# A change to a kernel

A Trainium2 kernel in Tile for eight cores. Each change is traced through the code before it is run; then its result is given, and at the end why.

## The inputs

From the reference program:

~~~python
kernel_name = 'mk_vit_tower_postln_d1_tok_img256_r4_0890c2'
~~~

The reference program's inputs, by name, type and shape, before any split over the cores:

~~~text
x: bfloat16 [128, 64, 64, 64]
L0_tok_ln_q_w: bfloat16 [64]
L0_tok_ln_q_b: bfloat16 [64]
L0_tok_Wq: bfloat16 [64, 64]
L0_tok_ln_kv_w: bfloat16 [64]
L0_tok_ln_kv_b: bfloat16 [64]
L0_tok_Wkv: bfloat16 [128, 64]
L0_tok_proj_w: bfloat16 [64, 64]
L0_tok_proj_b: bfloat16 [64]
L0_attn_w_qkv: bfloat16 [64, 192]
L0_attn_w_proj: bfloat16 [64, 64]
L0_attn_b_proj: bfloat16 [64]
L0_attn_slopes: bfloat16 [8]
L0_ffn_router_w: bfloat16 [8, 64]
L0_ffn_w1: bfloat16 [8, 64, 64]
L0_ffn_b1: bfloat16 [8, 64]
L0_ffn_w2: bfloat16 [8, 64, 64]
L0_ffn_b2: bfloat16 [8, 64]
~~~

## The kernel

This version passes the check below. Lines that stand in the diff are not repeated here, as marked.

~~~python
import concourse.bass as bass
import concourse.tile as tile
from concourse import mybir
F32 = mybir.dt.float32
BF = mybir.dt.bfloat16
AF = mybir.ActivationFunctionType
OP = mybir.AluOpType
AX = mybir.AxisListType
NPAIR = 8
EPS = 1e-5
def input_shard_spec():
    return {"x": (("core_a", "core_b", "hbm"), None, None, None)}
def kernel(tc, ins, outs):
    nc = tc.nc
    V, S, G, T, SY = nc.vector, nc.scalar, nc.gpsimd, nc.tensor, nc.sync
    x = ins["x"]
    out = outs[0]
    from contextlib import ExitStack
    with ExitStack() as es:
        cst = es.enter_context(tc.tile_pool(name="cst", bufs=1))
        xp = es.enter_context(tc.tile_pool(name="xp", bufs=4))
# ... lines 22 to 35 stand in the diff
        G.memset(idf[:], 0.0)
        G.affine_select(out=idf[:], in_=idf[:], compare_op=OP.not_equal, fill=1.0, base=0,
                        pattern=[[-1, 128]], channel_multiplier=1)
        idb = C([128, 128], BF, "idb")
        V.tensor_copy(idb[:], idf[:])
        onesbd = C([128, 128], BF, "onesbd")
        G.memset(onesbd[:], 0.0)
        G.memset(onesbd[0:64, 0:64], 1.0 / 64)
        G.memset(onesbd[64:128, 64:128], 1.0 / 64)
        cbd = C([128, 128], F32, "cbd")
        V.tensor_sub(cbd[:], idf[:], onesbd[:])
        cbd_b = C([128, 128], BF, "cbd_b")
        V.tensor_copy(cbd_b[:], cbd[:])
        cbd2_b = C([128, 128], BF, "cbd2_b")
        V.tensor_scalar_mul(cbd2_b[:], cbd[:], 2.0)
        poolw = C([128, 128], BF, "poolw")
        V.tensor_scalar_mul(poolw[:], idf[:], 1.0 / 16)
        cdup = C([64, 128], F32, "cdup")
        V.tensor_copy(cdup[:, 0:64], cbd[0:64, 0:64])
        V.tensor_copy(cdup[:, 64:128], cbd[0:64, 0:64])
        hm16 = C([128, 16], F32, "hm16")
        G.memset(hm16[:], 1.0)
        G.affine_select(out=hm16[:], in_=hm16[:], compare_op=OP.is_ge, fill=0.0, base=0,
                        pattern=[[-8, 16]], channel_multiplier=1)
        G.affine_select(out=hm16[:], in_=hm16[:], compare_op=OP.is_ge, fill=0.0, base=7,
                        pattern=[[8, 16]], channel_multiplier=-1)
        hm8 = C([128, 8], F32, "hm8")
        V.tensor_add(hm8[:], hm16[:, 0:8], hm16[:, 8:16])
        hsw = C([128, 2, 32], BF, "hsw")
        G.memset(hsw[:], 0.0)
        stw = C([128, 2, 32], BF, "stw")
        G.memset(stw[:], 0.0)
        for hf in range(2):
            V.tensor_copy(hsw[:, hf, 16 * hf:16 * hf + 16], hm16[:])
            G.memset(stw[0:64, hf, 16 * hf:16 * hf + 8], 1.0 / 64)
            G.memset(stw[64:128, hf, 16 * hf + 8:16 * hf + 16], 1.0 / 64)
        hbd = C([128, 128], F32, "hbd")
        V.tensor_copy(hbd[:].rearrange("p (a d) -> p a d", d=8), hm16[:].unsqueeze(2).to_broadcast([128, 16, 8]))
        def load(ap, shape, name, eng=None):
            t = C(shape, BF, name)
            (eng or S).dma_start(out=t[:], in_=ap)
            return t
        names = ["L0_tok_ln_q_w", "L0_tok_ln_q_b", "L0_tok_ln_kv_w", "L0_tok_ln_kv_b", "L0_tok_proj_b", "L0_attn_b_proj"]
        vecs = C([128, 6], BF, "vecs")
        b1raw = C([128, 4], BF, "b1raw")
        with nc.allow_non_contiguous_dma(reason="tiny vectors"):
            for i, nm in enumerate(names):
                for d in range(2):
                    S.dma_start(out=vecs[64 * d:64 * d + 64, i:i + 1], in_=ins[nm].rearrange("(p o) -> p o", o=1))
            S.dma_start(out=b1raw[:], in_=ins["L0_ffn_b1"].rearrange("(a b) f -> (b f) a", b=2))
        vf = C([128, 6], F32, "vf")
        V.tensor_copy(vf[:], vecs[:])
        b1 = C([128, 4], F32, "b1")
        V.tensor_copy(b1[:], b1raw[:])
        lnqw, lnqb, lnkw, lnkb, projb, bproj = [vf[:, i:i + 1] for i in range(6)]
        wkv = load(ins["L0_tok_Wkv"][:, :], [128, 64], "wkv")
        wq = load(ins["L0_tok_Wq"][:, :], [64, 64], "wq")
        prj = load(ins["L0_tok_proj_w"][:, :], [64, 64], "prj")
        wqkv = load(ins["L0_attn_w_qkv"][:, :], [64, 192], "wqkv")
        wpj = load(ins["L0_attn_w_proj"][:, :], [64, 64], "wpj")
        rw = load(ins["L0_ffn_router_w"][:, :], [8, 64], "rw")
        w1r = C([128, 8, 64], BF, "w1r")
        for d in range(2):
            S.dma_start(out=w1r[64 * d:64 * d + 64, :, :], in_=ins["L0_ffn_w1"].rearrange("e c f -> c e f"))
        w2r = C([128, 4, 64], BF, "w2r")
        S.dma_start(out=w2r[:], in_=ins["L0_ffn_w2"].rearrange("(a b) f c -> (b f) a c", b=2))
        b2r = load(ins["L0_ffn_b2"][:, :], [8, 64], "b2r")
        slop = C([128, 8], BF, "slop")
        S.dma_start(out=slop[:], in_=ins["L0_attn_slopes"].rearrange("(o h) -> o h", o=1).to_broadcast([128, 8]))
        nsl = C([128, 8], F32, "nsl")
        V.tensor_scalar_mul(nsl[:], slop[:], -1.0)
        def transpose_sb(src, rows, cols, name, dup=1):
            p = psA.tile([128, 128], BF, name="a", tag="a")
            T.transpose(p[0:cols, 0:rows], src, idb[0:rows, 0:rows])
            t = C([cols, dup * rows], F32, name)
            for d in range(dup):
                V.tensor_copy(t[:, d * rows:(d + 1) * rows], p[0:cols, 0:rows])
            return t
        def blockdiag(dst, ps, c0):
            G.memset(dst, 0.0)
            V.tensor_copy(dst[0:64, 0:64], ps[0:64, c0:c0 + 64])
            V.tensor_copy(dst[64:128, 64:128], ps[64:128, c0:c0 + 64])
        wkvT = transpose_sb(wkv[:], 128, 64, "wkvT")
        wkvTs = C([64, 128], F32, "wkvTs")
        V.tensor_scalar_mul(wkvTs[:], wkvT[:], lnkw[0:64])
        p = pa()
        T.matmul(p[:, 0:128], lhsT=cdup[:], rhs=wkvTs[:], start=True, stop=True)
        wk_bd = C([128, 128], BF, "wk_bd")
        blockdiag(wk_bd[:], p, 0)
        wv_bd = C([128, 128], BF, "wv_bd")
        G.memset(wv_bd[:], 0.0)
        wvv = wv_bd[:].rearrange("p (d i h) -> p i h d", i=2, h=8)
        for d in range(2):
            V.tensor_copy(wvv[64 * d:64 * d + 64, d, :, :], p[64 * d:64 * d + 64, 64:128].rearrange("p (h d) -> p h d", d=8))
        wqT = transpose_sb(wq[:], 64, 64, "wqT", dup=2)
        wqTs = C([64, 64], F32, "wqTs")
        V.tensor_scalar(wqTs[:], wqT[:, 0:64], lnqw[0:64], 0.125, op0=OP.mult, op1=OP.mult)
        p = pa()
        T.matmul(p[:, 0:64], lhsT=cdup[:], rhs=wqTs[:], start=True, stop=True)
        wq_bd = C([128, 128], BF, "wq_bd")
        blockdiag(wq_bd[:], p, 0)
        p = pa()
        T.matmul(p[:, 0:1], lhsT=wqT[:], rhs=lnqb[0:64], start=True, stop=True)
        bq = C([128, 1], F32, "bq")
        V.tensor_scalar_mul(bq[:], p[:, 0:1], 0.125)
        prjT = transpose_sb(prj[:], 64, 64, "prjT", dup=2)
        perm = C([64, 128], F32, "perm")
        V.tensor_copy(perm[:].rearrange("p (d i h) -> p i h d", i=2, h=8),
                      idf[0:64, 0:64].rearrange("p (h d) -> p h d", d=8).unsqueeze(1).to_broadcast([64, 2, 8, 8]))
        imk = C([128, 2], F32, "imk")
        for d in range(2):
            V.tensor_reduce(out=imk[:, d:d + 1], in_=hm16[:].rearrange("p (a i) -> p i a", i=2)[:, d, :], axis=AX.X, op=OP.add)
        prj_bd = C([128, 128], BF, "prj_bd")
        p = pa()
        idup = C([64, 128], F32, "idup")
        V.tensor_copy(idup[:, 0:64], idf[0:64, 0:64])
        V.tensor_copy(idup[:, 64:128], idf[0:64, 0:64])
        T.matmul(p[:, 0:64], lhsT=perm[:], rhs=prjT[:, 0:64], start=True, stop=True)
        for d in range(2):
            V.tensor_scalar_mul(prj_bd[:, 64 * d:64 * d + 64], p[:, 0:64], imk[:, d:d + 1])
        p = pa()
        wvTd = C([64, 128], F32, "wvTd")
        V.tensor_copy(wvTd[:, 0:64], wkvT[:, 64:128])
        V.tensor_copy(wvTd[:, 64:128], wkvT[:, 64:128])
        T.matmul(p[:, 0:1], lhsT=wvTd[:], rhs=lnkb[0:64], start=True, stop=True)
        bv = C([128, 1], F32, "bv")
        V.tensor_copy(bv[:], p[:, 0:1])
        p = pa()
        T.matmul(p[:, 0:1], lhsT=prjT[:], rhs=bv[0:64], start=True, stop=True)
        cprj = C([128, 1], F32, "cprj")
        V.tensor_add(cprj[:], p[:, 0:1], projb)
        wf = C([64, 192], F32, "wf")
        V.tensor_copy(wf[:], wqkv[:])
        lq_bd = C([128, 128], BF, "lq_bd")
        lk_bd = C([128, 128], BF, "lk_bd")
        lkv_bd = C([128, 256], BF, "lkv_bd")
        p = pa()
        T.matmul(p[:, 0:192], lhsT=idup[:], rhs=wf[:], start=True, stop=True)
        blockdiag(lq_bd[:], p, 0)
        blockdiag(lk_bd[:], p, 64)
        V.tensor_copy(lkv_bd[:, 0:128], lk_bd[:])
        blockdiag(lkv_bd[:, 128:256], p, 128)
        lqh = C([128, 8, 128], BF, "lqh")
        hcol = C([128, 8, 128], BF, "hcol")
        G.memset(hcol[:], 1.0)
# ... lines 181 to 187 stand in the diff
        wpc = C([128, 64], F32, "wpc")
        V.tensor_copy(wpc[:], p[:, 0:64])
        wpc_bd = C([128, 128], BF, "wpc_bd")
# ... lines 191 to 203 stand in the diff
        G.iota(jm[64:128], pattern=[[0, 1]], base=0, channel_multiplier=1, allow_small_or_imprecise_dtypes=True)
        irow = C([128, 64], F32, "irow")
        G.iota(irow[:], pattern=[[1, 64]], base=0, channel_multiplier=0, allow_small_or_imprecise_dtypes=True)
        dif = C([128, 64], F32, "dif")
        V.tensor_scalar(dif[:], irow[:], jm[:], 0.0, op0=OP.subtract, op1=OP.max)
        lm = C([128, 8, 64], F32, "lm")
        for h in range(8):
            S.activation(lm[:, h, :], dif[:], AF.Exp, scale=nsl[:, h:h + 1])
        V.tensor_scalar_mul(lm[:], lm[:], SC)
        for d in range(2):
            G.affine_select(out=lm[64 * d:64 * d + 64], in_=lm[64 * d:64 * d + 64], compare_op=OP.is_ge, fill=0.0, base=0,
                            pattern=[[0, 8], [1, 64]], channel_multiplier=-1)
        nslp = C([128, 1], F32, "nslp")
        ntmp = C([128, 8], F32, "ntmp")
        V.tensor_mul(ntmp[:], nsl[:], hm8[:])
        V.tensor_reduce(out=nslp[:], in_=ntmp[:], axis=AX.X, op=OP.add)
        qdt = C([128, 64], F32, "qdt")
        S.activation(qdt[:], irow[:], AF.Exp, scale=nslp[:])
        V.tensor_scalar_mul(qdt[:], qdt[:], SC)
        icol = C([128, 4], F32, "icol")
        for k, b0 in enumerate((64, 128, 192, 64)):
            G.iota(icol[:, k:k + 1], pattern=[[0, 1]], base=b0, channel_multiplier=-1, allow_small_or_imprecise_dtypes=True)
        V.tensor_scalar_max(icol[:], icol[:], 0.0)
        kdt = C([128, 4, 8], F32, "kdt")
        for k in range(4):
            S.activation(kdt[:, k, :], nsl[:], AF.Exp, scale=icol[:, k:k + 1])
        G.memset(kdt[64:128, 0, :], 0.0)
        G.memset(kdt[64:128, 3, :], 0.0)
        kdf = C([128, 4, 16, 8], F32, "kdf")
        for d in range(2):
            V.tensor_copy(kdf[:, :, 8 * d:8 * d + 8, :], kdt[:].unsqueeze(3).to_broadcast([128, 4, 8, 8]))
        w1p = C([128, 2, 4, 128], BF, "w1p")
        G.memset(w1p[:], 0.0)
        for d in range(2):
            V.tensor_copy(w1p[64 * d:64 * d + 64, d, :, :], w1r[64 * d:64 * d + 64].rearrange("p (a b) f -> p a (b f)", b=2))
        w2c = C([128, 4, 64], BF, "w2c")
        for a in range(4):
            p = psA.tile([128, 128], BF, name="a", tag="a")
            T.transpose(p[0:64, :], w2r[:, a, :], idb[:])
            w2T = C([64, 128], F32, "w2T%d" % a)
            V.tensor_copy(w2T[:], p[0:64, :])
            p2 = pa()
            T.matmul(p2[:, 0:64], lhsT=w2T[:], rhs=cdup[:, 0:64], start=True, stop=True)
            V.tensor_copy(w2c[:, a, :], p2[:, 0:64])
        rwT = transpose_sb(rw[:], 8, 64, "rwT")
        p = pa()
        T.matmul(p[:, 0:8], lhsT=idup[:], rhs=rwT[:], start=True, stop=True)
        rw_bd = C([128, 16], BF, "rw_bd")
        G.memset(rw_bd[:], 0.0)
        V.tensor_copy(rw_bd[0:64, 0:8], p[0:64, 0:8])
        V.tensor_copy(rw_bd[64:128, 8:16], p[64:128, 0:8])
        b2T = transpose_sb(b2r[:], 8, 64, "b2T")
        b2Td = C([64, 2, 16], F32, "b2Td")
        V.memset(b2Td[:], 0.0)
        V.tensor_copy(b2Td[:, 0, 0:8], b2T[:])
        V.tensor_copy(b2Td[:, 1, 8:16], b2T[:])
        b2c = C([16, 2, 64], BF, "b2c")
        for d in range(2):
            p = pa()
            T.matmul(p[0:16, 0:64], lhsT=b2Td[:, d, :], rhs=cdup[:, 0:64], start=True, stop=True)
            V.tensor_copy(b2c[:, d, :], p[0:16, 0:64])
# ... lines 265 to 304 stand in the diff
            qrs = wk.tile([128, 256], F32, name="qrs", bufs=1)
            rsqrt(qrs[:], qvp[:, 0:256], qrs[:])
            qn = wk.tile([128, 256], F32, name="qn", bufs=1)
# ... lines 308 to 355 stand in the diff
            G.tensor_mul(aw[:], er[:], rs[:].unsqueeze(1).to_broadcast([128, 16, 32]))
            awd = dr.tile([128, 512], BF, name="awd")
# ... lines 358 to 376 stand in the diff
            hf = wk.tile([128, 256], F32, name="hf", bufs=1)
            V.tensor_add(hf[:], h_ps[:, 0:256], pool_f[:])
            hhi = wk.tile([128, 256], BF, name="hhi")
# ... lines 380 to 386 stand in the diff
            lk = wk.tile([128, 256], BF, name="lk")
# ... lines 388 to 394 stand in the diff
            vtk = wk.tile([128, 2, 128], BF, name="vtk")
            S.copy(vtk[:], kv_ps[:].rearrange("p (c k) -> p c k", c=2)[:, :, 128:256])
            kdc = wk.tile([128, 4, 128], BF, name="kdc")
# ... lines 398 to 438 stand in the diff
                                 rhs=qbd[r0:r0 + 64, :, b0:b0 + 64], start=True, stop=True)
                    pm = ch.tile([128, 8, 64], BF, name="pm")
# ... lines 441 to 474 stand in the diff
            lg = wk.tile([128, 8, 8], F32, name="lg")
            V.tensor_copy(lg[:].rearrange("p a b -> p (a b)"), lg_ps[:, 0:64])
            m8 = wk.tile([128, 8, 8], F32, name="m8")
            for a in range(8):
                V.max(out=m8[:, a, :], in_=lg[:, a, :])
            sel = wk.tile([128, 8, 8], F32, name="sel")
# ... lines 481 to 487 stand in the diff
            V.tensor_reduce(out=z[:], in_=le[:], axis=AX.X, op=OP.add)
            lt = wk.tile([128, 8, 8], F32, name="lt")
            V.tensor_mul(lt[:], le[:], sel[:])
            den = wk.tile([128, 8], F32, name="den")
            V.tensor_reduce(out=den[:], in_=lt[:], axis=AX.X, op=OP.add)
            V.scalar_tensor_tensor(den[:], in0=z[:], scalar=1e-12, in1=den[:], op0=OP.mult, op1=OP.max)
            V.reciprocal(den[:], den[:])
# ... lines 495 to 501 stand in the diff
            ctd = dr.tile([16, 512], BF, name="ctd")
            SY.dma_start(out=ctd[:], in_=ct[:].rearrange("p k q -> p (k q)"))
            cb = wk.tile([128, 4, 2, 512], BF, name="cb", bufs=1)
            srcv = ctd[:].rearrange("(i a b) n -> b a i n", i=2, a=4)
# ... lines 506 to 584 stand in the diff
~~~

## The check

Each version is built for the chip and then run in the instruction-level simulator with its race detector on. The run must end, and the outputs must be finite and agree with the reference within bounds. A version can fail by a data race, a semaphore race, a deadlock, NaN or inf, wrong values, a read of memory that it has not written, or a refusal by the build. The simulator fills memory that was never written with NaN and refuses most reads of bytes that still belong to an earlier tile. Tile gives a tile its slot at its first write; tiles of one tag take their slots in the order in which the code first writes them, while other ready work may be reordered; a deadlock over slots is found when the kernel is built.

## Change 1, to the kernel above

~~~diff
--- before.py
+++ after.py
@@ -22,14 +22,16 @@
         wk = es.enter_context(tc.tile_pool(name="wk", bufs=2))
         ch = es.enter_context(tc.tile_pool(name="ch", bufs=4))
         dr = es.enter_context(tc.tile_pool(name="dr", bufs=2, space=bass.MemoryType.DRAM))
-        psA = es.enter_context(tc.tile_pool(name="psA", bufs=3, space=bass.MemoryType.PSUM))
-        psB = es.enter_context(tc.tile_pool(name="psB", bufs=2, space=bass.MemoryType.PSUM))
-        psH = es.enter_context(tc.tile_pool(name="psH", bufs=1, space=bass.MemoryType.PSUM))
+        psA = es.enter_context(tc.tile_pool(name="psA", bufs=2, space=bass.MemoryType.PSUM))
+        psD = es.enter_context(tc.tile_pool(name="psD", bufs=2, space=bass.MemoryType.PSUM))
+        psS = es.enter_context(tc.tile_pool(name="psS", bufs=1, space=bass.MemoryType.PSUM))
+        psL = es.enter_context(tc.tile_pool(name="psL", bufs=1, space=bass.MemoryType.PSUM))
         psY = es.enter_context(tc.tile_pool(name="psY", bufs=1, space=bass.MemoryType.PSUM))
+        psO = es.enter_context(tc.tile_pool(name="psO", bufs=1, space=bass.MemoryType.PSUM))
         def pa(name="a", dt=F32, n=512):
             return psA.tile([128, n], dt, name=name, tag="a")
-        def pb(name="b"):
-            return psB.tile([128, 512], F32, name=name, tag="b")
+        def pd(name="d"):
+            return psD.tile([128, 512], F32, name=name, tag="d")
         def C(shape, dt, name):
             return cst.tile(shape, dt, name=name)
         idf = C([128, 128], F32, "idf")
@@ -181,7 +183,6 @@
         for pat, bs, in (([[-1, 8], [0, 2], [1, 8], [0, 8]], 0),):
             G.affine_select(out=hcol[:], in_=hcol[:], compare_op=OP.is_equal, fill=0.0, base=bs, pattern=pat, channel_multiplier=0)
         V.tensor_mul(lqh[:], lq_bd[:].unsqueeze(1).to_broadcast([128, 8, 128]), hcol[:])
-        wvT = transpose_sb(wqkv[:, 128:192], 64, 64, "lwvT", dup=2)
         wpjT = transpose_sb(wpj[:], 64, 64, "wpjT", dup=2)
         p = pa()
         T.matmul(p[:, 0:64], lhsT=wpjT[:], rhs=cdup[:, 0:64], start=True, stop=True)
@@ -191,13 +192,6 @@
         G.memset(wpc_bd[:], 0.0)
         for d in range(2):
             V.tensor_copy(wpc_bd[64 * d:64 * d + 64, 64 * d:64 * d + 64], wpc[64 * d:64 * d + 64, :])
-        wpm = C([64, 8, 64], F32, "wpm")
-        for h in range(8):
-            V.tensor_scalar_mul(wpm[:, h, :], wpc[0:64, :], hm8[0:64, h:h + 1])
-        p = pa()
-        T.matmul(p[:], lhsT=wvT[:], rhs=wpm[:].rearrange("p a b -> p (a b)"), start=True, stop=True)
-        mp = C([128, 512], BF, "mp")
-        V.tensor_copy(mp[:], p[:])
         SC = 8.0 ** -0.5
         jm = C([128, 1], F32, "jm")
         G.iota(jm[0:64], pattern=[[0, 1]], base=0, channel_multiplier=1, allow_small_or_imprecise_dtypes=True)
@@ -265,40 +259,69 @@
         epsc = C([128, 1], F32, "epsc")
         V.memset(epsc[:], EPS)
         LNEXP = "natural_log_exp_and_others"
-        xts, sqs, abcs, hps, h2s, cbs = {}, {}, {}, {}, {}, {}
+        st = {}
         def rsqrt(out_, in_, tmp, scale=1.0):
             S.activation(tmp, in_, AF.Ln, bias=epsc[:], scale=scale)
             S.activation(out_, tmp, AF.Exp, scale=-0.5)
         def XV(t):
             return t[:].rearrange("p (ph i pw j) -> p i j ph pw", ph=16, i=4, pw=16, j=4)
+        def load_x(pr):
+            xt = xp.tile([128, 4096], BF, name="xt", tag="xt")
+            sq = xp.tile([128, 4096], BF, name="sq", tag="sq", bufs=2)
+            src = x[2 * pr:2 * pr + 2].rearrange("b c h w -> (b c) (h w)")
+            np_ = 4 if pr == 0 else 1
+            for k in range(np_):
+                w = 4096 // np_
+                SY.dma_start(out=xt[:, w * k:w * k + w], in_=src[:, w * k:w * k + w])
+            st[pr] = dict(xt=xt, sq=sq)
         def gL(pr):
-            xt = xp.tile([128, 4096], BF, name="xt", tag="xt", bufs=3)
-            SY.dma_start(out=xt[:], in_=x[2 * pr:2 * pr + 2].rearrange("b c h w -> (b c) (h w)"))
-            sq = xp.tile([128, 4096], BF, name="sq", tag="sq", bufs=2)
-            xts[pr], sqs[pr] = xt, sq
+            yield 0.0
+            load_x(pr)
             for k in range(4):
+                yield 0.1 + 0.08 * k
                 sl = slice(1024 * k, 1024 * k + 1024)
-                G.tensor_mul(sq[:, sl], xt[:, sl], xt[:, sl])
-                yield
-        def chunkmm(dst, lhsT, src, j, first=True, last=True):
+                xt, sq = st[pr]["xt"], st[pr]["sq"]
+                (V if pr == 0 and k % 2 else G).tensor_mul(sq[:, sl], xt[:, sl], xt[:, sl])
+        def chunkmm(dst, lhsT, src, j):
             for i in range(4):
                 T.matmul(dst[:, i * 128:(i + 1) * 128], lhsT=lhsT, rhs=src[:, i, :, 2 * j:2 * j + 2, :],
-                         start=(first and i == 0), stop=(last and i == 3), skip_group_check=True)
-        def gA(pr):
-            xv, sv = XV(xts[pr]), XV(sqs[pr])
+                         start=(i == 0), stop=(i == 3), skip_group_check=True)
+        def gA1(pr):
+            yield 0.05
+            d = st[pr]
+            xv, sv = XV(d["xt"]), XV(d["sq"])
             pl = pa("pl")
             for n in range(16):
                 T.matmul(pl[:, 0:256], lhsT=poolw[:], rhs=xv[:, n // 4, n % 4, :, :], start=(n == 0), stop=(n == 15), skip_group_check=True)
-            pool_f = wk.tile([128, 256], F32, name="pool_f")
-            S.activation(pool_f[:], pl[:, 0:256], AF.Identity, bias=cprj[:])
             pool_b = wk.tile([128, 256], BF, name="pool_b")
             S.copy(pool_b[:], pl[:, 0:256])
-            hps[pr] = pool_f
-            yield
+            pool_f = wk.tile([128, 256], F32, name="pool_f", bufs=3)
+            S.activation(pool_f[:], pl[:, 0:256], AF.Identity, bias=cprj[:])
+            d["pool_f"] = pool_f
+            yield 0.15
             qst = pa("qst")
             T.matmul(qst[:, 0:256], lhsT=cbd_b[:], rhs=pool_b[:], start=True, stop=True)
             qsq = wk.tile([128, 256], BF, name="qsq")
             S.activation(qsq[:], qst[:, 0:256], AF.Square)
+            def stat(src, name):
+                dst = pa(name)
+                for hf in range(2):
+                    for i in range(4):
+                        for g in range(4):
+                            j = 4 * hf + g
+                            T.matmul(dst[32 * g:32 * g + 32, i * 128:(i + 1) * 128],
+                                     lhsT=stw[:, hf, :], rhs=src[:, i, :, 2 * j:2 * j + 2, :],
+                                     start=(hf == 0 and i == 0), stop=(hf == 1 and i == 3), skip_group_check=True)
+                return dst
+            yield 0.25
+            mean_ps = stat(xv, "mean")
+            msq = wk.tile([128, 512], F32, name="msq", bufs=1)
+            S.activation(msq[:], mean_ps[:], AF.Square)
+            yield 0.45
+            ex2_ps = stat(sv, "ex2")
+            var = wk.tile([128, 512], F32, name="var", bufs=1)
+            V.tensor_sub(var[:], ex2_ps[:], msq[:])
+            yield 0.66
             qvp = pa("qvp")
             T.matmul(qvp[:, 0:256], lhsT=onesbd[:], rhs=qsq[:], start=True, stop=True)
             T.matmul(qvp[:, 256:512], lhsT=wq_bd[:], rhs=pool_b[:], start=True, stop=True)
@@ -308,48 +331,39 @@
             V.tensor_mul(qn[:], qvp[:, 256:512], qrs[:])
             qb = wk.tile([128, 256], BF, name="qb")
             V.tensor_scalar_add(qb[:], qn[:], bq[:])
-            yield
-            mean_ps = pb("mean")
-            ex2_ps = pb("ex2")
-            for (dst, src, w) in ((mean_ps, xv, stw), (ex2_ps, sv, stw)):
-                for hf in range(2):
-                    for i in range(4):
-                        for g in range(4):
-                            j = 4 * hf + g
-                            T.matmul(dst[32 * g:32 * g + 32, i * 128:(i + 1) * 128],
-                                     lhsT=w[:, hf, :], rhs=src[:, i, :, 2 * j:2 * j + 2, :],
-                                     start=(hf == 0 and i == 0), stop=(hf == 1 and i == 3), skip_group_check=True)
-                yield
-            msq = wk.tile([128, 512], F32, name="msq", bufs=1)
-            S.activation(msq[:], mean_ps[:], AF.Square)
-            var = wk.tile([128, 512], F32, name="var")
-            V.tensor_sub(var[:], ex2_ps[:], msq[:])
+            d["qb"] = qb
+            yield 0.7
             rst = wk.tile([128, 512], F32, name="rst")
             rsqrt(rst[:], var[:], var[:])
-            yield
-            s_ps = pb("s")
+            d["rst"] = rst
+        def gA2(pr):
+            d = st[pr]
+            xv, qb, rst = XV(d["xt"]), d["qb"], d["rst"]
+            s_ps = psS.tile([128, 512], F32, name="s", tag="s")
             for j in range(8):
-                kp = pa("kp")
+                yield 0.02 + 0.05 * j
+                kp = pd("kp")
                 chunkmm(kp, wk_bd[:], xv, j)
                 pkq = ch.tile([128, 16, 32], BF, name="pkq")
                 V.tensor_mul(pkq[:], kp[:].rearrange("p (n q) -> p n q", n=16),
                              qb[:, 32 * j:32 * j + 32].unsqueeze(1).to_broadcast([128, 16, 32]))
                 T.matmul(s_ps[32 * (j % 4):32 * (j % 4) + 32, :], lhsT=hsw[:, j // 4, :],
                          rhs=pkq[:].rearrange("p n q -> p (n q)"), start=(j // 4 == 0), stop=(j // 4 == 1), skip_group_check=True)
-                yield
+            yield 0.45
             ss = wk.tile([128, 16, 32], BF, name="ss")
             V.tensor_mul(ss[:].rearrange("p n q -> p (n q)"), s_ps[:], rst[:])
             mx = wk.tile([128, 32], BF, name="mx")
             V.tensor_reduce(out=mx[:], in_=ss[:].rearrange("p n q -> p q n"), axis=AX.X, op=OP.max)
             sd = wk.tile([128, 16, 32], BF, name="sd")
             V.tensor_sub(sd[:], ss[:], mx[:].unsqueeze(1).to_broadcast([128, 16, 32]))
-            yield
+            yield 0.6
             ee = wk.tile([128, 16, 32], BF, name="ee")
             S.activation(ee[:], sd[:], AF.Exp)
-            sm = wk.tile([128, 32], F32, name="sm")
-            V.tensor_reduce(out=sm[:], in_=ee[:].rearrange("p n q -> p q n"), axis=AX.X, op=OP.add)
+            sm = pd("sm")
+            for n in range(16):
+                T.matmul(sm[:, 0:32], lhsT=idb[:], rhs=ee[:, n, :], start=(n == 0), stop=(n == 15), skip_group_check=True)
             rs = wk.tile([128, 32], F32, name="rs")
-            V.reciprocal(rs[:], sm[:])
+            V.reciprocal(rs[:], sm[:, 0:32])
             er = wk.tile([128, 16, 32], F32, name="er", bufs=1)
             G.tensor_mul(er[:].rearrange("p n q -> p (n q)"), ee[:].rearrange("p n q -> p (n q)"), rst[:])
             aw = wk.tile([128, 16, 32], BF, name="aw")
@@ -358,19 +372,20 @@
             SY.dma_start(out=awd[:], in_=aw[:].rearrange("p n q -> p (n q)"))
             abc = wk.tile([128, 8, 512], BF, name="abc")
             src = awd[:].rearrange("(a i) t -> i a t", i=16)
-            for d in range(8):
-                SY.dma_start(out=abc[16 * d:16 * d + 16, :, :], in_=src)
-            abcs[pr] = abc
-            yield
-        def gB(pr):
-            xv, abc, pool_f = XV(xts[pr]), abcs[pr], hps[pr]
-            h_ps = psH.tile([128, 512], F32, name="h", tag="h")
+            for k in range(8):
+                SY.dma_start(out=abc[16 * k:16 * k + 16, :, :], in_=src)
+            d["abc"] = abc
+        def gB1(pr):
+            d = st[pr]
+            xv, abc, pool_f = XV(d["xt"]), d["abc"], d["pool_f"]
             av = wk.tile([128, 8, 16, 32], BF, name="av", bufs=1)
             for j in range(8):
-                vp = pa("vp")
+                yield 0.04 + 0.05 * j
+                vp = pd("vp")
                 chunkmm(vp, wv_bd[:], xv, j)
                 V.tensor_mul(av[:, j, :, :].rearrange("p n q -> p (n q)"), vp[:], abc[:, (j % 4) * 2 + j // 4, :])
-                yield
+            yield 0.45
+            h_ps = pd("h")
             for n in range(16):
                 T.matmul(h_ps[:, 0:256].rearrange("p (j q) -> p j q", j=8), lhsT=prj_bd[:], rhs=av[:, :, n, :], start=(n == 0),
                          stop=(n == 15), skip_group_check=True)
@@ -380,7 +395,7 @@
             S.copy(hhi[:], hf[:])
             hlo = wk.tile([128, 256], BF, name="hlo")
             V.scalar_tensor_tensor(hlo[:], in0=hf[:], scalar=bproj, in1=hhi[:], op0=OP.add, op1=OP.subtract)
-            yield
+            yield 0.55
             qk_ps = pa("qk")
             T.matmul(qk_ps[:, 0:256], lhsT=lq_bd[:], rhs=hhi[:], start=True, stop=True)
             T.matmul(qk_ps[:, 256:512], lhsT=lk_bd[:], rhs=hhi[:], start=True, stop=True)
@@ -388,7 +403,7 @@
             S.copy(lk[:], qk_ps[:, 256:512])
             qdc = wk.tile([128, 3, 64], BF, name="qdc")
             V.tensor_mul(qdc[:], qk_ps[:, 64:256].rearrange("p (b i) -> p b i", b=3), qdt[:].unsqueeze(1).to_broadcast([128, 3, 64]))
-            yield
+            yield 0.6
             kv_ps = pa("kvp")
             for c in range(2):
                 T.matmul(kv_ps[:, 256 * c:256 * c + 256], lhsT=hhi[:, 128 * c:128 * c + 128], rhs=lkv_bd[:], start=True, stop=True)
@@ -398,41 +413,30 @@
             V.tensor_mul(kdc[:, 0:3, :], kv_ps[:, 0:128].unsqueeze(1).to_broadcast([128, 3, 128]),
                          kdf[:, 0:3].rearrange("p k a d -> p k (a d)"))
             V.tensor_mul(kdc[:, 3, :], kv_ps[:, 256:384], kdf[:, 3].rearrange("p a d -> p (a d)"))
-            yield
-            st_ps = pa("st")
-            T.matmul(st_ps[:, 0:384], lhsT=vtk[:, 0, :], rhs=kdc[:, 0:3, :].rearrange("p a b -> p (a b)"), start=True, stop=False, skip_group_check=True)
-            T.matmul(st_ps[:, 256:384], lhsT=vtk[:, 1, :], rhs=kdc[:, 3, :], start=False, stop=True, skip_group_check=True)
-            stm = wk.tile([128, 3, 128], BF, name="stm")
-            V.tensor_mul(stm[:], st_ps[:, 0:384].rearrange("p (b k) -> p b k", b=3), hbd[:].unsqueeze(1).to_broadcast([128, 3, 128]))
-            sp_ps = pa("sp")
-            for b in range(3):
-                T.matmul(sp_ps[:, 128 * b:128 * b + 128], lhsT=stm[:, b, :], rhs=wpc_bd[:], start=True, stop=True)
-            spb = wk.tile([128, 3, 128], BF, name="spb")
-            S.copy(spb[:].rearrange("p a b -> p (a b)"), sp_ps[:, 0:384])
-            yield
-            qbd = wk.tile([128, 8, 256], BF, name="qbd", bufs=1)
+            qbd = wk.tile([128, 8, 256], BF, name="qbd")
             for hg in range(4):
+                yield 0.62 + 0.06 * hg
                 qp = pa("qp")
                 for k in range(2):
                     T.matmul(qp[:, 256 * k:256 * k + 256], lhsT=lqh[:, 2 * hg + k, :], rhs=hhi[:], start=True, stop=True)
                 S.copy(qbd[:, 2 * hg:2 * hg + 2, :].rearrange("p a b -> p (a b)"), qp[:])
-                yield
-            y = psY.tile([128, 2, 512], F32, name="y", tag="y")
-            for par in range(2):
-                for k, src in enumerate((hhi, hlo)):
-                    T.matmul(y[:, par, 0:128].rearrange("p (b i) -> p b i", b=2), lhsT=cbd_b[:],
-                             rhs=src[:].rearrange("p (b e i) -> p e b i", b=2, e=2)[:, par, :, :], start=(k == 0), stop=False, skip_group_check=True)
-            for b in range(1, 4):
-                T.matmul(y[:, b % 2, 64 * (b // 2):64 * (b // 2) + 64], lhsT=spb[:, b - 1, :], rhs=qdc[:, b - 1, :],
-                         start=False, stop=False, skip_group_check=True)
+            yield 0.85
+            st_ps = pd("st")
+            for b in range(3):
+                T.matmul(st_ps[:, 128 * b:128 * b + 128], lhsT=kdc[:, b, :], rhs=vtk[:, 0, :], start=(b == 0), stop=(b < 2), skip_group_check=True)
+            T.matmul(st_ps[:, 256:384], lhsT=kdc[:, 3, :], rhs=vtk[:, 1, :], start=False, stop=True, skip_group_check=True)
+            stm = wk.tile([128, 3, 128], BF, name="stm")
+            V.tensor_mul(stm[:], st_ps[:, 0:384].rearrange("p (b k) -> p b k", b=3), hbd[:].unsqueeze(1).to_broadcast([128, 3, 128]))
+            d.update(hhi=hhi, hlo=hlo, lk=lk, qdc=qdc, vtk=vtk, qbd=qbd, stm=stm)
+        def gB2(pr):
+            d = st[pr]
+            hhi, hlo, lk, qdc, vtk, qbd, stm = [d[k] for k in ("hhi", "hlo", "lk", "qdc", "vtk", "qbd", "stm")]
+            o_ps = psL.tile([128, 512], F32, name="lo", tag="lo")
             for c in range(2):
                 for im in range(2):
+                    yield 0.03 + 0.1 * (2 * c + im)
                     r0 = 64 * im
-                    vq_ps = pa("vq")
-                    T.matmul(vq_ps[:], lhsT=hhi[r0:r0 + 64, 128 * c:128 * c + 128], rhs=mp[r0:r0 + 64, :], start=True, stop=True)
-                    vq = ch.tile([128, 512], BF, name="vq")
-                    S.copy(vq[:], vq_ps[:])
-                    sc_ps = pa("sc")
+                    sc_ps = pd("sc")
                     for e in range(2):
                         b0 = 128 * c + 64 * e
                         T.matmul(sc_ps[64 * e:64 * e + 64, :], lhsT=lk[r0:r0 + 64, b0:b0 + 64],
@@ -441,34 +445,49 @@
                     V.tensor_mul(pm[:].rearrange("p a b -> p (a b)"), sc_ps[:], lm[:].rearrange("p a b -> p (a b)"))
                     for h in range(8):
                         for e in range(2):
-                            T.matmul(y[r0:r0 + 64, e, 64 * c:64 * c + 64], lhsT=vq[64 * e:64 * e + 64, 64 * h:64 * h + 64],
-                                     rhs=pm[64 * e:64 * e + 64, h, :], start=False, stop=(h == 7 and c == 1), skip_group_check=True)
-                    yield
-            yc = y[:, :, 0:128]
-            ysq = wk.tile([128, 2, 128], BF, name="ysq")
-            S.activation(ysq[:], yc, AF.Square)
+                            c0 = 128 * c + 64 * im + 8 * h
+                            T.matmul(o_ps[64 * e:64 * e + 64, c0:c0 + 8], lhsT=pm[64 * e:64 * e + 64, h, :],
+                                     rhs=vtk[64 * e:64 * e + 64, c, 64 * im + 8 * h:64 * im + 8 * h + 8],
+                                     start=True, stop=True, skip_group_check=True)
+            yield 0.42
+            ob = wk.tile([128, 2, 128], BF, name="ob")
+            S.copy(ob[:].rearrange("p a b -> p (a b)"), o_ps[:, 0:256])
+            oT = pa("oT")
+            for c in range(2):
+                T.matmul(oT[:, 128 * c:128 * c + 128], lhsT=ob[:, c, :], rhs=idb[:], start=(c == 0), stop=False, skip_group_check=True)
+            for b in range(1, 4):
+                T.matmul(oT[:, 64 * b:64 * b + 64], lhsT=stm[:, b - 1, :], rhs=qdc[:, b - 1, :],
+                         start=False, stop=(b == 3), skip_group_check=True)
+            oTb = wk.tile([128, 256], BF, name="oTb")
+            S.copy(oTb[:], oT[:, 0:256])
+            yield 0.5
+            y = psY.tile([128, 512], F32, name="y", tag="y")
+            for k, src in enumerate((hhi, hlo)):
+                T.matmul(y[:, 0:256], lhsT=cbd_b[:], rhs=src[:], start=(k == 0), stop=False, skip_group_check=True)
+            T.matmul(y[:, 0:256], lhsT=wpc_bd[:], rhs=oTb[:], start=False, stop=True, skip_group_check=True)
+            ysq = wk.tile([128, 256], BF, name="ysq")
+            S.activation(ysq[:], y[:, 0:256], AF.Square)
+            yield 0.72
             yv = pa("yv")
-            T.matmul(yv[:, 0:256], lhsT=onesbd[:], rhs=ysq[:].rearrange("p a b -> p (a b)"), start=True, stop=True)
-            yrs = wk.tile([128, 2, 128], F32, name="yrs")
-            rsqrt(yrs[:].rearrange("p a b -> p (a b)"), yv[:, 0:256], yrs[:].rearrange("p a b -> p (a b)"))
-            yield
-            h2 = wk.tile([128, 2, 2, 64], F32, name="h2", bufs=1)
-            V.tensor_mul(h2[:].rearrange("p b e i -> p e b i"), yc.rearrange("p e (b i) -> p e b i", b=2),
-                         yrs[:].rearrange("p e (b i) -> p e b i", b=2))
-            h2f = h2[:].rearrange("p b e i -> p (b e i)")
+            T.matmul(yv[:, 0:256], lhsT=onesbd[:], rhs=ysq[:], start=True, stop=True)
+            yrs = wk.tile([128, 256], F32, name="yrs")
+            rsqrt(yrs[:], yv[:, 0:256], yrs[:])
+            yield 0.78
+            h2 = wk.tile([128, 256], F32, name="h2", bufs=1)
+            V.tensor_mul(h2[:], y[:, 0:256], yrs[:])
             h2h = wk.tile([128, 256], BF, name="h2h", bufs=4)
-            S.copy(h2h[:], h2f)
+            S.copy(h2h[:], h2[:])
             h2l = wk.tile([128, 256], BF, name="h2l", bufs=4)
-            V.tensor_sub(h2l[:], h2f, h2h[:])
-            h2s[pr] = (h2h, h2l)
-            yield
+            V.tensor_sub(h2l[:], h2[:], h2h[:])
+            d["h2"] = (h2h, h2l)
         def TQ(t):
             return t[:].rearrange("p (q t) -> p t q", t=2)
         def gR(u):
-            lg_ps = pa("lg")
+            yield 0.0
+            lg_ps = pd("lg")
             for k2 in range(2):
                 for t in range(2):
-                    for k, src in enumerate(h2s[2 * u + k2]):
+                    for k, src in enumerate(st[2 * u + k2]["h2"]):
                         c0 = 32 * k2 + 16 * t
                         T.matmul(lg_ps[:, c0:c0 + 16], lhsT=TQ(src)[:, t, :], rhs=rw_bd[:],
                                  start=(c0 == 0 and k == 0), stop=(k2 == 1 and t == 1 and k == 1), skip_group_check=True)
@@ -481,7 +500,6 @@
             V.tensor_tensor(sel[:], lg[:], m8[:, :, 1:2].to_broadcast([128, 8, 8]), op=OP.is_ge)
             ld = wk.tile([128, 8, 8], F32, name="ld")
             V.tensor_sub(ld[:], lg[:], m8[:, :, 0:1].to_broadcast([128, 8, 8]))
-            yield
             le = wk.tile([128, 8, 8], F32, name="le")
             S.activation(le[:], ld[:], AF.Exp)
             z = wk.tile([128, 8], F32, name="z")
@@ -495,7 +513,7 @@
             cw = wk.tile([128, 8, 8], BF, name="cw")
             V.tensor_mul(cw[:], lt[:], den[:].unsqueeze(2).to_broadcast([128, 8, 8]))
             ct = wk.tile([16, 4, 128], BF, name="ct")
-            cp = psA.tile([128, 4, 128], BF, name="cp", tag="a")
+            cp = psD.tile([128, 4, 128], BF, name="cp", tag="d")
             for k in range(4):
                 T.transpose(cp[0:16, k, :], cw[:].rearrange("p (k i) e -> p k (i e)", k=4)[:, k, :], idb[:])
             V.tensor_copy(ct[:], cp[0:16])
@@ -506,79 +524,82 @@
             for e2 in range(2):
                 for im in range(2):
                     SY.dma_start(out=cb[64 * e2:64 * e2 + 64, :, im, :], in_=srcv[e2, :, im, :].unsqueeze(0).to_broadcast([64, 4, 512]))
-            cbs[u] = (ct, cb)
-            yield
-        def gC(u):
-            ct, cb = cbs[u]
-            o = psY.tile([128, 2, 512], F32, name="o", tag="y")
-            for k2 in range(2):
-                h2h, h2l = h2s[2 * u + k2]
-                for t in range(2):
-                    ob = o[:, k2, 128 * t:128 * t + 128]
-                    for k, src in enumerate((h2h, h2l)):
-                        T.matmul(ob, lhsT=TQ(src)[:, t, :], rhs=cbd2_b[:], start=(t == 0 and k == 0), stop=False, skip_group_check=True)
-                    T.matmul(ob, lhsT=ct[:, 2 * k2 + t, :], rhs=b2c[:].rearrange("p a b -> p (a b)"), start=False, stop=False, skip_group_check=True)
+            st["c%d" % u] = (ct, cb, wk.tile([128, 4, 128], BF, name="mine"))
+        def gC(pr):
+            u, k2 = pr // 2, pr % 2
+            yield 0.14
+            ct, cb, mine = st["c%d" % u]
+            h2h, h2l = st[pr]["h2"]
             S.preload_act_table(AF.Gelu)
+            o = psO.tile([128, 512], F32, name="o", tag="o")
+            for t in range(2):
+                ob = o[:, 128 * t:128 * t + 128]
+                for k, src in enumerate((h2h, h2l)):
+                    T.matmul(ob, lhsT=TQ(src)[:, t, :], rhs=cbd2_b[:], start=(t == 0 and k == 0), stop=False, skip_group_check=True)
+                T.matmul(ob, lhsT=ct[:, 2 * k2 + t, :], rhs=b2c[:].rearrange("p a b -> p (a b)"), start=False, stop=False, skip_group_check=True)
             for a in range(4):
-                for k2 in range(2):
-                    h2h, h2l = h2s[2 * u + k2]
-                    hp = pa("hp")
-                    for im in range(2):
-                        T.matmul(hp[:, 256 * im:256 * im + 256], lhsT=w1p[:, im, a, :], rhs=TQ(h2h), start=True, stop=True)
-                    ge = ch.tile([128, 2, 256], BF, name="ge")
-                    S.activation(ge[:].rearrange("p a b -> p (a b)"), hp[:], AF.Gelu, bias=b1[:, a:a + 1])
-                    gc = ch.tile([128, 2, 2, 128], BF, name="gc")
-                    (V if u == 3 else G).tensor_mul(gc[:].rearrange("p i t q -> p i (t q)"), ge[:], cb[:, a, :, 256 * k2:256 * k2 + 256])
-                    for im in range(2):
-                        for t in range(2):
-                            T.matmul(o[:, k2, 128 * t + 64 * im:128 * t + 64 * im + 64], lhsT=gc[:, im, t, :], rhs=w2c[:, a, :],
-                                     start=False, stop=(a == 3), skip_group_check=True)
-                yield
+                yield 0.2 + 0.08 * a
+                hp = pa("hp")
+                for im in range(2):
+                    T.matmul(hp[:, 256 * im:256 * im + 256], lhsT=w1p[:, im, a, :], rhs=TQ(h2h), start=True, stop=True)
+                ge = ch.tile([128, 2, 256], BF, name="ge")
+                S.activation(ge[:].rearrange("p a b -> p (a b)"), hp[:], AF.Gelu, bias=b1[:, a:a + 1])
+                gc = ch.tile([128, 2, 2, 128], BF, name="gc")
+                (V if pr >= 6 else G).tensor_mul(gc[:].rearrange("p i t q -> p i (t q)"), ge[:], cb[:, a, :, 256 * k2:256 * k2 + 256])
+                for im in range(2):
+                    for t in range(2):
+                        T.matmul(o[:, 128 * t + 64 * im:128 * t + 64 * im + 64], lhsT=gc[:, im, t, :], rhs=w2c[:, a, :],
+                                 start=False, stop=(a == 3), skip_group_check=True)
+            yield 0.5
             S.preload_act_table_set(LNEXP)
-            osq = wk.tile([128, 2, 256], F32, name="osq", bufs=1)
-            S.activation(osq[:], o[:, :, 0:256], AF.Square)
-            ov = wk.tile([128, 8], F32, name="ov")
-            V.tensor_reduce(out=ov[:], in_=osq[:].rearrange("p k (g c) -> p (k g) c", c=64), axis=AX.X, op=OP.add)
+            yield 0.62
+            osq = wk.tile([128, 256], F32, name="osq", bufs=1)
+            S.activation(osq[:], o[:, 0:256], AF.Square)
+            ov = wk.tile([128, 4], F32, name="ov")
+            V.tensor_reduce(out=ov[:], in_=osq[:].rearrange("p (g c) -> p g c", c=64), axis=AX.X, op=OP.add)
+            yield 0.75
             rsqrt(ov[:], ov[:], ov[:], scale=1.0 / 64)
-            mine = wk.tile([128, 4, 128], BF, name="mine")
-            for k2 in range(2):
-                V.tensor_mul(mine[:, 2 * k2:2 * k2 + 2, :].rearrange("p i (t c) -> p t i c", t=2),
-                             o[:, k2, 0:256].rearrange("p (t i c) -> p t i c", t=2, i=2),
-                             ov[:, 4 * k2:4 * k2 + 4].rearrange("p (t i) -> p t i", t=2).unsqueeze(3).to_broadcast([128, 2, 2, 64]))
-            yield
-            every = wk.tile([128, 8, 4, 128], BF, name="every")
-            with tc.collective(replica_groups=[list(range(8))], shared_outs=[every[:]], sems=1) as cc:
-                (recv,) = cc.sems
-                cc.remote_dma_broadcast_einops(every[:].rearrange("p r a b -> p r (a b)"), mine[:].rearrange("p a b -> p (a b)"),
-                                               remote_sem=recv, repeat="R p f -> S p R f")
-                cc.wait_inc(recv, 16, acquire=[every[:]])
-            ovw = out.rearrange("(r s i) (p t) c -> s r p i (t c)", r=8, s=4, t=2)
-            for r in range(8):
-                (SY if r % 2 or u < 3 else S).dma_start(out=ovw[u, r], in_=every[:, r, :, :])
-            yield
-        def seq(*gs):
-            for g in gs:
-                yield from g
+            V.tensor_mul(mine[:, 2 * k2:2 * k2 + 2, :].rearrange("p i (t c) -> p t i c", t=2),
+                         o[:, 0:256].rearrange("p (t i c) -> p t i c", t=2, i=2),
+                         ov[:].rearrange("p (t i) -> p t i", t=2).unsqueeze(3).to_broadcast([128, 2, 2, 64]))
+            if k2 == 1:
+                yield 0.95
+                every = wk.tile([128, 8, 4, 128], BF, name="every", bufs=1)
+                with tc.collective(replica_groups=[list(range(8))], shared_outs=[every[:]], sems=1) as cc:
+                    (recv,) = cc.sems
+                    cc.remote_dma_broadcast_einops(every[:].rearrange("p r a b -> p r (a b)"), mine[:].rearrange("p a b -> p (a b)"),
+                                                   remote_sem=recv, repeat="R p f -> S p R f")
+                    cc.wait_inc(recv, 16, acquire=[every[:]])
+                ovw = out.rearrange("(r s i) (p t) c -> s r p i (t c)", r=8, s=4, t=2)
+                for r in range(8):
+                    (SY if r % 2 or u < 3 else S).dma_start(out=ovw[u, r], in_=every[:, r, :, :])
         def merge(*gs):
-            gs = list(gs)
-            while gs:
-                for g in list(gs):
-                    try:
-                        next(g)
-                    except StopIteration:
-                        gs.remove(g)
+            live = []
+            for k, g in enumerate(gs):
+                live.append([next(g), k, g])
+            while live:
+                e = min(live)
+                try:
+                    e[0] = next(e[2])
+                except StopIteration:
+                    live.remove(e)
         with tc.manual_schedule(engines={mybir.EngineType.Activation}):
             S.preload_act_table_set(LNEXP)
-            merge(gL(0))
-            for t in range(NPAIR + 1):
+            merge(gL(0), gA1(0))
+            for t in range(12):
                 gs = []
+                if t >= 4 and t % 2 == 0:
+                    gs.append(gR((t - 4) // 2))
+                if t + 1 < NPAIR:
+                    gs += [gL(t + 1)]
+                if 1 <= t and t - 1 < NPAIR:
+                    gs.append(gB1(t - 1))
+                if 2 <= t and t - 2 < NPAIR:
+                    gs.append(gB2(t - 2))
                 if t < NPAIR:
-                    gs.append(gA(t))
+                    gs.append(gA2(t))
+                if 4 <= t:
+                    gs.append(gC(t - 4))
                 if t + 1 < NPAIR:
-                    gs.append(gL(t + 1))
-                if t >= 1:
-                    gs.append(gB(t - 1))
-                if t >= 3 and t % 2 == 1:
-                    gs.append(seq(gR((t - 3) // 2), gC((t - 3) // 2)))
+                    gs += [gA1(t + 1)]
                 merge(*gs)
-            merge(seq(gR(3), gC(3)))
~~~

### Trace

1. Hunk lines.
 - Pools: psA 3→2, psB and psH go, psD 2, psS 1, psL 1, psO 1 come, psY keeps one slot.
 - Setup: `lwvT`, `wpm`, `mp` go.
 - gL/load_x: xt takes the pool's 4 slots, x of pair 0 comes in 4 DMAs, some squares move to V.
 - gA splits into gA1 (pool, statistics, `qb`, `rst`) and gA2 (scores, softmax, `abc`); `sm` moves to PSUM.
 - gB splits into gB1 and gB2; `st_ps` is transposed; `vq`, `spb`, `sp` go; `o_ps`, `ob`, `oT`, `oTb` come; y shrinks to one bank.
 - gR: `lg`, `cp` move to tag "d"; `mine` is allocated there.
 - gC works per pair, with `o` in psO and `every` at one slot.
 - merge orders segments by yielded key; the loop runs 12 steps.

2. PSUM count: 2+2+1+1+1+1 = 8 banks of 2 KiB. Each new tile is `[128, 512]` F32 = 2048 B, one bank; `cp` is 1024 B. The old count was 3+2+1 plus the two-bank y = 8. It fits. Every printed use of `pb`, psB and psH is on a minus line, and `mp`, `wvT`, `wpm` have no reader left.

3. SBUF: xt adds 8192 B, qbd 4096, pool_f 1024, ob and oTb 2048 together. Against that, every gives back 8192, vq 4096, var 2048, wpm+mp+lwvT 3584, spb 1536, osq 1024. The sum falls by about 5 KB, so space is not in question.

4. Merge: `live` entries are `[key, k, g]`. Since k is unique, `min` never compares generators. Does any generator read a dictionary entry too early? First calls happen before any key runs.
 - gA2(t) reads `d["qb"]`, `d["rst"]` at once; gA1(t) set them in step t-1, and for t=0 `merge(gL(0), gA1(0))` did.
 - gB1(t-1) reads `abc`, `pool_f`, set by the end of step t-1. gB2(t-2) reads what `d.update` stored in step t-1.
 - gA1(t+1) yields 0.05 first, and gL's `load_x` runs at 0.0.
 - gR(u) runs wholly at 0.0 of step 2u+4; h2 of pair 2u+1 was stored in step 2u+3. gC reads `c%d` at 0.14, later.
 - Last: t=11 gives gC(7), with c3 made at t=10. All names exist.

5. sq writes come at 0.1, 0.18, 0.26, 0.34; the read `stat(sv, "ex2")` is at 0.45. Writers precede the reader in trace order.

6. Slots of tags "a" and "d": is any tile held across a yield while others need a slot? pl, qst, mean, ex2, qvp, qk, kvp, qp, oT, yv, hp and kp, vp, h, st, sc, sm, lg, cp are each filled and drained inside one segment. Two slots suffice in trace order. Tiles held across yields are `s`, `lo`, `y`, `o`, each in its own pool, one generator per step: s drained at 0.45, lo at 0.42, y at 0.78, o at 0.75. The next step's write then finds the slot free.

7. Slots of SBUF values across steps, at t=5.
 - xt(6) is written while xt(5), xt(4) live: 3 of 4.
 - pool_f(6) at 0.05 while pool_f(4) is read at 0.45: 3 of 3.
 - hhi(4) written at 0.45 while gB2(3) reads hhi(3) until 0.5: 2 of 2, hhi(2) finished in step 4. The same holds for hlo, lk, qdc, vtk, qbd, stm.
 - h2(3) written at 0.78 while h2(2) is live; h2(1) was last read at 0.44: 2 of 4.
 - rst, qb: 2 of 2. cb, one slot: cb(0) is last read by gC(1) at t=5, cb(1) is written at t=6.
 - mine(0): filled at t=4 and 5, sent at 0.95 of t=5; two slots.

 ACT is pinned to the traced order, and each of its needs is earlier in that order. No cycle appears.

8. `every` with one slot: could a peer's broadcast for u+1 overwrite bytes that `(SY if r % 2 or u < 3 else S).dma_start(out=ovw[u, r]...` still reads? The slot was already reused before (four rounds on two slots), and `shared_outs=[every[:]]` still declares the region, with `acquire=[every[:]]` on the wait. Only the distance of reuse shrinks. The collective's internals are not printed.

9. Activation tables: gC sets Gelu at 0.14 and LNEXP at 0.5. Ln or Exp elsewhere: gR at 0.0, gA2 at 0.6, gA1 at 0.66 and 0.7, gB2 at 0.72, gC at 0.75. Between 0.14 and 0.5 only Square and copies join the Gelus, so no Exp lands under the wrong preload.

10. `st_ps`: lhsT=kdc[:, b], rhs=vtk gives [k, v]. b=0 has start and clears the bank's bits; b=1, 2 overwrite; the fourth matmul adds onto 256:384. That is the transpose of the old result, and the mask `hbd` is symmetric. Then `lhsT=stm[:, b - 1, :], rhs=qdc` gives [v, i], which `wpc_bd` maps to outputs, as `spb` did.

11. `o_ps`: K = 64 keys, pm[64e.., h, :] stationary, vtk[64e.., c, 64im+8h..+8] moving. First trip c=0, im=0, h=0: columns 0:8. Last: c=1, im=1, h=7: columns 248:256. All 128 partitions × 256 columns are written once. Each start clears bits only, and the Trainium skill's PSUM page says the data stays; nothing accumulates here. `oT` with idb turns [token, 128 features] into [feature, token], c=0 clears, c=1 overwrites, and the states add at 64b = 64, 128, 192. Token 64b belongs to block b=2c+e, so the columns agree. y is then in token order, matching h2's contiguous columns.

12. Row tiles: e=0 uses rows 0–63 and output partitions 0–63; e=1 rows 64–127 and partitions 64–127. Both write one bank with nothing between them, where the old y gave each e its own bank. Do they collide? The Trainium skill's PSUM page measures the error for two row tiles in one bank × quadrant; here the quadrants are 0–1 against 2–3. The same page also quotes a vendor sentence forbidding different row tiles in one bank at all. By the measured rule this is clean; by the broader sentence it is not. This stays the open risk.

13. `sm`: 16 matmuls with idb sum ee over n into 32 columns; `V.reciprocal(rs[:], sm[:, 0:32])` reads PSUM, legal for Vector. The operands of GpSimd's multiplies (ee, rst, er, rs, aw, xt, sq, ge, cb, gc) are all in SBUF.

14. gC per pair: osq [128, 256] gives four 64-wide sums; `ov` views as (t i), and `mine[:, 2*k2:2*k2+2]` is filled by pairs 2u and 2u+1 before the send at k2==1. Precision: ob, oTb and wpc_bd round to BF where vq, spb and mp did; sizes are comparable, with a small chance of flipping a routing choice.

15. Weighing: names, slots, banks, tables and algebra close. The riskiest new access is the `o_ps` pair of row tiles, closed by `o_ps[64 * e:64 * e + 64, c0:c0 + 8]`, which keeps them in separate quadrants. The forecast is a pass, with a bank conflict as the likeliest alternative.

Verdict before the run: it passes the check (chance of passing: 77 in 100).

### Result

The version passed the check.

## Why change 1 passed

A near version read memory that it had not written, or went out of bounds:

~~~text
concourse.bass_interp.WorkerFailure: Worker process crashed during simulation: 1 (exit code 1), 2 (exit code 1), 3 (exit code 1), 4 (exit code 1), 5 (exit code 1), 6 (exit code 1), 7 (exit code 1), 8 (exit code 1)
Worker 1 raised RuntimeError: Attempt to read data for sbuf tensor sq_411 (id: 82) accessed memory that's uninitialized
(The other workers' errors are in this exception's `raised`, and on stderr.)
~~~

From that version to this one:

~~~diff
--- before.py
+++ after.py
@@ -279,5 +279,5 @@
             load_x(pr)
             for k in range(4):
-                yield 0.3 + 0.1 * k
+                yield 0.1 + 0.08 * k
                 sl = slice(1024 * k, 1024 * k + 1024)
                 xt, sq = st[pr]["xt"], st[pr]["sq"]
@@ -423,6 +423,7 @@
             yield 0.85
             st_ps = pd("st")
-            T.matmul(st_ps[:, 0:384], lhsT=vtk[:, 0, :], rhs=kdc[:, 0:3, :].rearrange("p a b -> p (a b)"), start=True, stop=False, skip_group_check=True)
-            T.matmul(st_ps[:, 256:384], lhsT=vtk[:, 1, :], rhs=kdc[:, 3, :], start=False, stop=True, skip_group_check=True)
+            for b in range(3):
+                T.matmul(st_ps[:, 128 * b:128 * b + 128], lhsT=kdc[:, b, :], rhs=vtk[:, 0, :], start=(b == 0), stop=(b < 2), skip_group_check=True)
+            T.matmul(st_ps[:, 256:384], lhsT=kdc[:, 3, :], rhs=vtk[:, 1, :], start=False, stop=True, skip_group_check=True)
             stm = wk.tile([128, 3, 128], BF, name="stm")
             V.tensor_mul(stm[:], st_ps[:, 0:384].rearrange("p (b k) -> p b k", b=3), hbd[:].unsqueeze(1).to_broadcast([128, 3, 128]))
~~~

The weakest place is the statistic over squares. gA1 reads all of sq after `yield 0.45` in `ex2_ps = stat(sv, "ex2")`, while gL writes it in four pieces. `merge` advances the generator with the smallest key, so a square counts as a writer only if its key comes earlier; Tile draws dependencies from the traced order. `yield 0.1 + 0.08 * k` gives 0.10, 0.18, 0.26, 0.34, all before 0.45.

The near version's `yield 0.3 + 0.1 * k` gives 0.3, 0.4, 0.5, 0.6. At 0.45 columns 0:2048 are written. With hf=0, j runs 0 to 3 and ph 0 to 7, which stays in those columns; with hf=1, j runs 4 to 7 and reaches columns 2048:4096, still unwritten. The message says just this: `sbuf tensor sq_411` is uninitialized. It names no pair; pair 0, in `merge(gL(0), gA1(0))`, is likely. The deciding rule, traced order by key, comes from the code.

The near version's other difference left `st_ps` as [v, k], which then contracts v against the k of `qdc`; likely wrong values, but not run, since the read stopped the run first.

The trace in hindsight. The forecast was right. Step 5 decided it: writes at 0.1 to 0.34, read at 0.45, the order that the near version breaks. Step 10 covers the near version's other difference.

Step 8 rested on collective internals that are not printed; the checker reported no race with `every` at one slot, which settles that doubt for the check only. Step 12's doubt, two row tiles writing different quadrants of the `o_ps` bank, raised no report in the simulator. On a chip it is not run; the PSUM page measures the error for one bank × quadrant and quotes a broader vendor prohibition. Step 14's rounding doubt is settled for the check: values stayed within bounds.

To carry over. Where generators are merged by yielded keys, list for each tile written and read within one merge the key of every partial write and of the first read that spans them all, and check that the last write's key is the smaller, starting with the first merge.
